# A change to a kernel

A Trainium2 kernel in raw Bass. Each change is traced through the code before it is run; then its result is given, and at the end why.

## The inputs

From the reference program:

~~~python
kernel_name = 'mk_seq_postln_d2_jaxref_r4_d88a14'
~~~

The reference program's inputs, by name, type and shape:

~~~text
L0_attn_x: float32 [4, 2048, 256]
L0_attn_Wq: float32 [256, 256]
L0_attn_bq: float32 [256]
L0_attn_Wk: float32 [256, 256]
L0_attn_bk: float32 [256]
L0_attn_Wv: float32 [256, 256]
L0_attn_bv: float32 [256]
L0_attn_Wo: float32 [256, 256]
L0_attn_bo: float32 [256]
L0_attn_orf: float32 [64, 16]
L0_ffn_w_gate: float32 [704, 256]
L0_ffn_w_up: float32 [704, 256]
L0_ffn_w_down: float32 [256, 704]
L1_attn_wq: float32 [256, 256]
L1_attn_wk_a: float32 [64, 256]
L1_attn_wk_b: float32 [256, 64]
L1_attn_wv_a: float32 [64, 256]
L1_attn_wv_b: float32 [256, 64]
L1_attn_wo: float32 [256, 256]
L1_ffn_w_router: float32 [256, 8]
L1_ffn_wi: float32 [8, 256, 1024]
L1_ffn_wo: float32 [8, 1024, 256]
~~~

## The kernel

This version passes the check below. Parts that the changes do not touch are left out, as marked.

~~~python
from contextlib import ExitStack
import numpy as np
import concourse.bass as bass
from concourse import mybir
F32 = mybir.dt.float32
BF16 = mybir.dt.bfloat16
I32 = mybir.dt.int32
U32 = mybir.dt.uint32
ALU = mybir.AluOpType
ACT = mybir.ActivationFunctionType
AX = mybir.AxisListType.X
P = 128
NT = 64
D = 256
CH = 16
EPS_LN = 1e-5
# ... lines 17 to 22 left out
class Queue:
    def __init__(self, sem):
        self.sem, self.items = sem, []
    def do(self, fn):
        d = Done(self.sem)
        self.items.append((fn, d))
        return d
    def wait(self, *dones):
        for d in dones:
            if d is not None:
                d.needed = True
                self.items.append((None, d))
    def number(self):
        n = 0
        for fn, d in self.items:
            if fn is not None and d.needed and d.sem is self.sem:
                n += 1
                d.value = n
    def emit(self, eng):
        seen = {}
        for fn, d in self.items:
            if fn is None:
# ... lines 45 to 47 left out
            else:
                ins = fn(eng)
                if d.sem is not self.sem:
                    ins.then_inc(d.sem, 16)
                elif d.needed:
                    ins.then_inc(d.sem, 1)
class Dmas:
    def __init__(self, queue, sems):
        self.queue, self.sems, self.n, self.last = queue, sems, 0, [None] * len(sems)
    def start(self, fn):
# ... lines 58 to 60 left out
        if self.last[i] is not None:
# ... lines 62 to 64 left out
        self.queue.items.append((fn, d))
# ... lines 66 to 72 left out
def program(nc, t, ctx):
    def sb(name, shape, dt=F32):
        return ctx.enter_context(nc.sbuf_tensor(name, shape, dt))
    def sem(name):
        return ctx.enter_context(nc.semaphore(name))
    def dram(name, shape, dt=F32):
        return nc.dram_tensor(name, shape, dt, kind="Internal").ap()
    PE, AC, VE, PO, SP = (Queue(sem(n)) for n in ("s_pe", "s_act", "s_dve", "s_pool", "s_sp"))
    dma = Dmas(SP, [sem(f"s_d{i}") for i in range(24)])
# ... lines 82 to 97 stand in the diff
        w = (w + 7) // 8 * 8
        v = arena[:, top[0]:top[0] + w]
        top[0] += w
        assert top[0] <= ARENA, top[0]
        if dt != F32:
            v = v.bitcast(dt)
        v = v[:, 0:n]
        if len(shape) == 3:
            v = v.rearrange("p (a b) -> p a b", a=shape[1])
        elif len(shape) == 4:
            v = v.rearrange("p (a b c) -> p a b c", a=shape[1], b=shape[2])
        elif len(shape) == 5:
            v = v.rearrange("p (a b c d) -> p a b c d", a=shape[1], b=shape[2], c=shape[3])
        return v
    def load(dst, src):
        return dma.start(lambda e: e.dma_start(dst, src))
    def copy(q, dst, src):
        if q is AC:
            return AC.do(lambda e: e.activation(dst, src, ACT.Copy))
        return q.do(lambda e: e.tensor_copy(dst, src))
    def mm(out, a, b, start=True, stop=True, skip=False):
        return PE.do(lambda e: e.matmul(out, a, b, start=start, stop=stop, skip_group_check=skip))
    def tr(out, a, n=P):
        return PE.do(lambda e: e.transpose(out, a, ident[0:n, 0:n]))
    def tt(q, out, a, b, op):
        return q.do(lambda e: e.tensor_tensor(out, a, b, op))
    def ts(q, out, a, s1, s2, op0, op1=None):
        if op1 is None:
            return q.do(lambda e: e.tensor_scalar(out, a, s1, None, op0))
        return q.do(lambda e: e.tensor_scalar(out, a, s1, s2, op0, op1))
    def stt(out, a, s, b, op0, op1):
        return VE.do(lambda e: e.scalar_tensor_tensor(out=out, in0=a, scalar=s, in1=b, op0=op0, op1=op1))
    def red(out, a, op, **k):
        return VE.do(lambda e: e.tensor_reduce(out, a, AX, op, **k))
    def act(out, a, f, bias=0.0, scale=1.0):
        return AC.do(lambda e: e.activation(out, a, f, bias=bias, scale=scale))
    ready = {}
# ... lines 135 to 146 stand in the diff
        for j in range(4):
# ... lines 148 to 163 stand in the diff
    def quant(x, n, sc, rs, xn, c, done, split=True, out=None):
        b = n // 16
        blk = lambda v: v.rearrange("p (b k) -> p b k", k=16)
        wide = lambda v: v.unsqueeze(2).to_broadcast([P, b, 16])
        VE.wait(*done)
        d = red(rs, blk(x), ALU.max, apply_absolute_value=True)
        VE.wait(d)
        d = ts(VE, sc, rs, 1.0 / 6.0, 1e-12, ALU.mult, ALU.max)
        VE.wait(d)
        d = VE.do(lambda e: e.reciprocal(rs, sc))
        VE.wait(d)
        d = ts(VE, rs, rs, 1.0 - 2.0 ** -24, None, ALU.mult)
        VE.wait(d)
        d = tt(VE, blk(xn), blk(x), wide(rs), ALU.mult)
        VE.wait(d)
        d = ts(VE, c.bitcast(I32), xn.bitcast(I32), 0x7F800000, None, ALU.bitwise_and)
        VE.wait(d)
        d = ts(VE, c, c, 1.0, MAGIC, ALU.max, ALU.mult)
        q = PO if split else VE
        q.wait(d)
        d = tt(q, xn, xn, c, ALU.add)
        q.wait(d)
        d = tt(q, xn, xn, c, ALU.subtract)
        VE.wait(d)
        out = xn if out is None else out
        return tt(VE, blk(out), blk(xn), wide(sc), ALU.mult)
# ... lines 190 to 192 left out
    mark0 = top[0]
# ... lines 194 to 198 left out
    zero = VE.do(lambda e: e.memset(W[:, :], 0.0))
    for name, dst in (("wg", wgT), ("wu", wuT), ("wd", wdT)):
        SP.wait(zero if name == "wg" else q)
        if name == "wd":
            d = [load(W[:, 0:1408].rearrange("p (a b) -> p a b", a=2), t["wd"].rearrange("(a p) b -> p a b", p=P))]
        else:
            d = [load(W[:, 0:1280].rearrange("p (a b) -> p a b", a=5), t[name][0:640, :].rearrange("(a p) b -> p a b", p=P)),
                 load(W[0:64, 1280:1536], t[name][640:704, :])]
        q = quant(W[:, :], 1536, wsc, wrs, wxn, wc, d + ([last_tr] if last_tr else []), split=False)
        PE.wait(q, ready["ident"])
        for a in range(6):
# ... lines 210 to 213 left out
            for kt in range(2):
                o = bk[0:n, kt * P:(kt + 1) * P] if name == "wd" else bk[:, kt * P:kt * P + n]
                src = wxn[:, kt * 704 + a * P:kt * 704 + a * P + n] if name == "wd" else wxn[0:n, a * 256 + kt * P:a * 256 + (kt + 1) * P]
                last_tr = PE.do(lambda e, o=o, src=src, k=(P if name == "wd" else n): e.transpose(o, src, ident[0:k, 0:k]))
            AC.wait(last_tr)
            if name == "wd":
                evs.append(copy(AC, dst[0:n, a, :], bk[0:n, 0:256]))
            else:
                evs.append(copy(AC, dst[:, :, a * P:a * P + n], bk[:, 0:256].rearrange("p (k n) -> p k n", k=2)[:, :, 0:n]))
    ready["w4"] = evs[-1]
    bfree = [[evs[-2]], [evs[-1]]] + [[] for _ in range(6)]
    top[0] = mark0
    SP.wait(last_tr)
    PO.wait(last_tr)
# ... lines 228 to 230 left out
    wl = {n: load(WT[n].rearrange("p a b -> p (a b)"), t[f"W{n}T"]) for n in "kvqo"}
    bqk = {n: take([P, 2]) for n in "qk"}
    bl = {n: load(bqk[n], t["b" + n]) for n in "qk"}
# ... lines 234 to 238 left out
    SP.wait(z)
# ... lines 240 to 254 left out
    aT = [take([P, 2, 512]) for _ in range(2)]
    xl = []
    for C in range(CH):
        xl.append(load(X[:, 4 * C:4 * C + 4, :], t["x"][512 * C:512 * C + 512, :].rearrange("(a p) d -> p a d", p=P)))
    xo = []
    for C in range(CH):
        PO.wait(xl[C], bl["o"])
# ... lines 262 to 270 left out
    def fetch(C):
        i = nx[0] % 3
        nx[0] += 1
        SP.wait(*xT_free[i])
        return i, load(xT[i].rearrange("p a b -> p (a b)"), t["xT"][C, :, :])
    def project(w, xi, xd):
        i = nq[0] % 2
        nq[0] += 1
        PE.wait(wl[w], xd)
        e = []
        for ht in range(2):
            PE.wait(*bfree[ht])
# ... lines 283 to 287 left out
        PO.wait(*e, *q2_free[i])
# ... lines 289 to 295 left out
    final0 = []
    for n, (kind, C) in enumerate(order):
        if n + 2 < len(order):
            pass
        xi, xd = pend.pop(0)
        c = C % 4
        if kind == "k":
# ... lines 303 to 314 left out
            def kv(j, f, pd):
                PE.wait(pd, ev[j])
# ... lines 317 to 324 left out
            for j in range(4):
                bb = 2 + 2 * (j % 2)
                PE.wait(*e, s, wb, nl, *bfree[bb])
                for ht in range(2):
                    mm(bank(bb + ht), qT[i][:, ht, j * P:(j + 1) * P], Wblk, True, False)
                    d = mm(bank(bb + ht), q2[i][:, ht, j * P:(j + 1) * P], nblk, False, True)
# ... lines 331 to 336 left out
                PO.wait(a)
                a = ts(PO, phi[f], phi[f], 1e-6, 0.125, ALU.add, ALU.mult)
# ... lines 339 to 343 left out
            if c == 3:
                VE.wait(dk, kz, *kv_free)
                src = bank(7)[:, 0:264].rearrange("p (a b) -> p a b", a=8)
                copy(VE, kvV[0:64, :, 0:16], src[0:64, :, 0:16])
                copy(VE, kvV[64:128, :, 16:32], src[64:128, :, 16:32])
                copy(VE, kvD[0:64, :, 0:16], src[0:64, :, 32:33].to_broadcast([64, 8, 16]))
                kvd = copy(VE, kvD[64:128, :, 16:32], src[64:128, :, 32:33].to_broadcast([64, 8, 16]))
                bfree[7] = [kvd]
        else:
            i, e, s, last = project("q", xi, xd)
            xT_free[xi] = [last]
            for ht in range(2):
                ds = []
                PE.wait(*e, s, wb, nl)
                for j in range(4):
                    PE.wait(*bfree[2 + j])
                    r = slice(32 * j, 32 * j + 32)
                    mm(bank(2 + j), Wblk[r, P * j:P * j + P], qT[i][r, ht, :], True, False)
                for j in range(4):
                    r = slice(32 * j, 32 * j + 32)
                    ds.append(mm(bank(2 + j), nblk[r, P * j:P * j + P], q2[i][r, ht, :], False, True))
                pq = phq[ht]
                adds = []
                for g in range(2):
                    AC.wait(ds[2 * g + 1], *phq_free[ht])
                    a = act(pq[:, 2 * g:2 * g + 2, :].rearrange("p a b -> p (a b)"), bank(2 + 2 * g, 2), ACT.Exp)
                    bfree[2 + 2 * g] = bfree[3 + 2 * g] = [a]
                    PO.wait(a)
                    v = pq[:, 2 * g:2 * g + 2, :]
                    adds.append(ts(PO, v, v, 1e-6, 0.125, ALU.add, ALU.mult))
                PE.wait(*adds, kvd, *bfree[6], *bfree[7])
                for j in range(4):
                    r = slice(32 * j, 32 * j + 32)
                    mm(bank(7)[r, :], kvD[:, 4 * ht + j, :], pq[:, j, :])
                d1 = PE.items[-1][1]
                for j in range(4):
                    r = slice(32 * j, 32 * j + 32)
                    d = mm(bank(6)[r, :], kvV[:, 4 * ht + j, :], pq[:, j, :])
                phq_free[ht] = [d]
                VE.wait(d1, *rB_free)
                a = VE.do(lambda e: e.reciprocal(rB, bank(7)))
                bfree[7] = [a]
                VE.wait(a, d, *aT_free[C % 2])
                at = tt(VE, aT[C % 2][:, ht, :], bank(6), rB, ALU.mult)
# ... lines 388 to 391 left out
            wr = []
            for j in range(4):
                bb = j % 2
                PE.wait(at, wl["o"], *bfree[bb])
                for k in range(2):
                    d = mm(bank(bb)[:, 0:256], aT[C % 2][:, k, j * P:(j + 1) * P], WT["o"][:, k, :], k == 0, k == 1)
                T = 4 * C + j
                VE.wait(d, xo[C])
# ... lines 400 to 407 stand in the diff
    s0 = [PE.items[-1][1], final0[-1][-1], kvd]
    NB = 3
    xq = [take([P, 256]) for _ in range(NB)]
    xc = [take([P, 256]) for _ in range(NB)]
    xs = [[take([P, 16]) for _ in range(2)] for _ in range(NB)]
    xqT = [take([P, 2, P]) for _ in range(2)]
    sg = [take([P, 704]) for _ in range(2)]
    hh = [take([P, 704]) for _ in range(NB)]
    hn = [take([P, 704]) for _ in range(NB)]
    hc = [take([P, 704]) for _ in range(NB)]
    hs = [[take([P, 44]) for _ in range(2)] for _ in range(NB)]
    hT = [take([P, 6, P]) for _ in range(2)]
    for q in (AC, VE, PO, PE):
        q.wait(*s0)
    xq_free, hn_free = [[] for _ in range(NB)], [[] for _ in range(NB)]
# ... lines 423 to 425 left out
    def quant_x(T):
        i = T % NB
        return quant(X[:, T, :], 256, xs[i][0], xs[i][1], xq[i], xc[i], final0[T // 4] + xq_free[i])
    def up(T, xd):
        i, b = T % NB, T % 2
        PE.wait(xd, *bfree[6])
        for k in range(2):
            d = tr(bank(6)[:, k * P:(k + 1) * P], xq[i][:, k * P:(k + 1) * P])
        xq_free[i] = [d]
        AC.wait(d, *xqT_free[b])
        a = copy(AC, xqT[b], bank(6)[:, 0:256].rearrange("p (a b) -> p a b", a=2))
        bfree[6] = [a]
        PE.wait(a, ready["w4"])
        for w, b0 in ((wgT, 0), (wuT, 2)):
            PE.wait(*bfree[b0], *bfree[b0 + 1])
            for k in range(2):
                for n in range(2):
                    d = mm(bank(b0 + n)[:, 0:352], xqT[b][:, k, :], w[:, k, n * 352:(n + 1) * 352], k == 0, k == 1)
# ... lines 444 to 451 left out
        h = tt(VE, hh[i].rearrange("p (a b) -> p a b", a=2), v, sg[b].rearrange("p (a b) -> p a b", a=2), ALU.mult)
        bfree[2] = bfree[3] = [h]
# ... lines 454 to 458 left out
    def down(T, qd):
        i, b = T % NB, T % 2
        PE.wait(qd, *bfree[4], *bfree[5])
        for g in range(2):
            for k in range(3):
                kk = 3 * g + k
                n = 64 if kk == 5 else P
                d = PE.do(lambda e, g=g, k=k, kk=kk, n=n: e.transpose(bank(4 + g)[0:n, k * P:(k + 1) * P],
                                                                     hn[i][:, kk * P:kk * P + n], ident[:, :]))
            if g == 0:
                AC.wait(d, *hT_free[b])
                a = copy(AC, hT[b][:, 0:3, :].rearrange("p a b -> p (a b)"), bank(4)[:, 0:384])
                bfree[4] = [a]
            else:
                AC.wait(d)
                a1 = copy(AC, hT[b][:, 3:5, :].rearrange("p a b -> p (a b)"), bank(5)[:, 0:256])
                a2 = copy(AC, hT[b][0:64, 5, :], bank(5)[0:64, 256:384])
                bfree[5] = [a2]
        hn_free[i] = [d]
        PE.wait(a, a1, a2, *bfree[7])
        for k in range(6):
            n = 64 if k == 5 else P
            d = mm(bank(7)[:, 0:256], hT[b][0:n, k, :], wdT[0:n, k, :], k == 0, k == 5)
        hT_free[b] = [d]
        VE.wait(d)
        w = tt(VE, X[:, T, :], bank(7)[:, 0:256], X[:, T, :], ALU.add)
# ... lines 485 to 490 stand in the diff
        if T + 2 < NT:
            xds[T + 2] = quant_x(T + 2)
        if T < NT:
            hds[T] = up(T, xds[T])
        if 0 <= T - 1 < NT:
            qds[T - 1] = quant_h(T - 1, hds[T - 1])
        if 0 <= T - 2:
# ... lines 498 to 520 stand in the diff
    mrow = take([P, 2, P], BF16)
# ... lines 522 to 543 stand in the diff
            d = mm(bank(0)[:, 256 * k + P * o:256 * k + P * o + P], wq1[:, o, k * P:(k + 1) * P], rot[:, o, :])
    for o in range(2):
        dk_ = mm(bank(1)[0:64, P * o:P * o + P], wkb[:, o, :], rot[:, o, :])
    AC.wait(d)
# ... lines 548 to 653 stand in the diff
        AC.wait(d, *mrow_free)
        a = copy(AC, mrow[0:64, 0, :], bank(bb)[0:64, 0:P])
        VE.wait(a)
        r = tt(VE, mres[0:64, :], bank(bb)[0:64, 0:P], mrow[0:64, 0, :], ALU.subtract)
        bfree[bb] = [r]
        VE.wait(r)
# ... lines 660 to 686 stand in the diff
            if u == 0:
                PE.wait(*rows, ones_d)
            PE.wait(*bfree[b0])
            for i in range(2):
                s = slots[2 * hp + i]
                d = mm(bank(b0 + i), KS[0:98, s, kt * P:(kt + 1) * P], QS[0:98, s, qc * 512:(qc + 1) * 512])
            f = nu[0] % 4
            nu[0] += 1
            AC.wait(d, *PBF[f])
            a = act(Pb[f], bank(b0, 2), ACT.Exp, scale=0.25)
# ... lines 697 to 709 stand in the diff
                fb, ab = exps.pop(u)
                PE.wait(aa, ab, vd)
                if kt == 0:
# ... lines 713 to 793 stand in the diff
    gk = take([P, 2, 64])
    mk = take([P, 2, 64, 8])
    M = take([P, 16, 2, 32], BF16)
    tot = take([P, 1024])
    inc = take([P, 1024])
    pos = take([P, 1024])
    slotf = take([P, 2, 64])
    sloti = take([P, 2, 64], U32)
    zt = take([P, 5120])
# ... lines 803 to 830 stand in the diff
    AC.wait(c1)
    c1 = act(pr, L, ACT.Exp)
    VE.wait(c1)
    c1 = red(m1, pr, ALU.add)
    VE.wait(c1)
    c1 = VE.do(lambda e: e.reciprocal(m1, m1))
    VE.wait(c1)
    c1 = tt(VE, pr, pr, bc8(m1), ALU.mult)
    for k in range(2):
        VE.wait(c1)
        c1 = red(gk[:, k, :], pr, ALU.max)
        VE.wait(c1)
        c1 = tt(VE, tmp, pr, bc8(gk[:, k, :]), ALU.is_equal)
        VE.wait(c1)
        c1 = stt(tmp.rearrange("p a b -> p (a b)"), tmp.rearrange("p a b -> p (a b)"), -8.0,
                 iot[:, 0, :, :].rearrange("p a b -> p (a b)"), ALU.mult, ALU.add)
        VE.wait(c1)
        c1 = red(m1, tmp, ALU.min)
        VE.wait(c1)
        c1 = tt(VE, mk[:, k, :, :], tmp, bc8(m1), ALU.is_equal)
        VE.wait(c1)
        for g in range(2):
            cM = copy(VE, M[:, 8 * g:8 * g + 8, k, :].rearrange("p e t -> p t e"), mk[:, k, 32 * g:32 * g + 32, :])
        if k == 0:
            c1 = stt(pr.rearrange("p a b -> p (a b)"), mk[:, k, :, :].rearrange("p a b -> p (a b)"), -2.0,
                     pr.rearrange("p a b -> p (a b)"), ALU.mult, ALU.add)
    PE.wait(cM, tb)
    Mf = M.rearrange("p a b c -> p (a b c)")
    for i in range(2):
        mm(bank(4 + i), trib[:, P:2 * P], Mf[:, 512 * i:512 * i + 512])
    for i in range(2):
        d = mm(bank(6 + i), trib[:, 0:P], Mf[:, 512 * i:512 * i + 512])
    VE.wait(d)
    c1 = copy(VE, tot, bank(4, 2))
    VE.wait(c1)
    c1 = VE.do(lambda e: e.tensor_tensor_scan(out=inc, data0=seg, data1=tot, initial=0.0, op0=ALU.mult, op1=ALU.add))
    VE.wait(c1)
    c1 = tt(VE, inc, inc, tot, ALU.subtract)
    VE.wait(c1)
    c1 = tt(VE, pos, bank(6, 2), inc, ALU.add)
    VE.wait(c1)
    c1 = ts(VE, inc, pos, float(CAP), 1e5, ALU.is_ge, ALU.mult)
    VE.wait(c1)
    c1 = tt(VE, pos, pos, inc, ALU.add)
    pos5 = pos.rearrange("p (a k c) -> p a k c", a=16, k=2)
    for k in range(2):
        VE.wait(c1)
        for g in range(2):
            c1 = tt(VE, tmp[:, 32 * g:32 * g + 32, :], pos5[:, 8 * g:8 * g + 8, k, :].rearrange("p e t -> p t e"),
                    iot[:, 1, 32 * g:32 * g + 32, :], ALU.add)
        VE.wait(c1)
        c1 = tt(VE, tmp, tmp, mk[:, k, :, :], ALU.mult)
        VE.wait(c1)
# ... lines 884 to 890 stand in the diff
            disp.append(pdma.start(lambda e, T=T, k=k: e.indirect_dma_start(
                out=xin[:, :], out_offset=bass.IndirectOffsetOnAxis(ap=sloti[:, k, T:T + 1], axis=0),
                in_=X[:, T, :], in_offset=None, bounds_check=SLOTS - 1, oob_is_err=False)))
    top[0] -= 5120
    wi = [take([P, 2, 1024]) for _ in range(2)]
    wo = [take([P, 8, 256]) for _ in range(2)]
    xr = [take([P, 3, 256]) for _ in range(2)]
    xrT = [take([P, 2, 320]) for _ in range(2)]
    h3 = [take([P, 8, 320]) for _ in range(2)]
    er = [take([P, 3, 256]) for _ in range(2)]
    yb = [take([P, 256]) for _ in range(8)]
    wfree, hfree, xrfree, xrTfree, erfree = [[], []], [[], []], [[], []], [[], []], [[], []]
    SP.wait(zl)
    SEGS = [(0, 128), (128, 128), (256, 64)]
    wloads = {}
    def wload(e_):
        i = e_ % 2
        SP.wait(*wfree[i])
        wloads[e_] = [load(wi[i].rearrange("p a b -> p (a b)"), t["wi"][e_, :, :]),
                      load(wo[i].rearrange("p a b -> p (a b)"), t["wo2"][e_, :, :])]
    wload(0)
    wload(1)
    SP.wait(*disp)
    eod = []
    bfree = [[] for _ in range(8)]
    for b_ in range(4, 8):
        bfree[b_] = [c1]
    for e_ in range(8):
        i = e_ % 2
        SP.wait(*xrfree[i])
        base = 320 * e_
        d1 = [load(xr[i][:, 0:2, :], xin[base:base + 256, :].rearrange("(a p) d -> p a d", p=P)),
              load(xr[i][0:64, 2, :], xin[base + 256:base + 320, :])]
        PE.wait(*d1)
        for k in range(2):
            PE.wait(*bfree[k])
            for s, (o, n) in enumerate(SEGS):
                d = tr(bank(k)[:, o:o + n], xr[i][0:n, s, k * P:(k + 1) * P], n)
            VE.wait(d, *xrTfree[i])
            a = copy(VE, xrT[i][:, k, :], bank(k)[:, 0:320])
# ... lines 931 to 934 left out
        for f in range(8):
            bb = 2 + f % 3
            PE.wait(*bfree[bb])
            for k in range(2):
                d = mm(bank(bb)[:, 0:320], wi[i][:, k, f * P:(f + 1) * P], xrT[i][:, k, :], k == 0, k == 1)
# ... lines 940 to 943 left out
            else:
                a = ts(VE, h3[i][:, f, :], bank(bb)[:, 0:320], 0.0, None, ALU.max)
            bfree[bb] = [a]
            ha.append(a)
        xrTfree[i] = [d]
        PE.wait(*ha)
        for s, (o, n) in enumerate(SEGS):
            bb = 5 + s
            PE.wait(*bfree[bb])
            for f in range(8):
                d = mm(bank(bb)[0:n, 0:256], h3[i][:, f, o:o + n], wo[i][:, f, :], f == 0, f == 7)
            AC.wait(d, *erfree[i])
            a = copy(AC, er[i][0:n, s, :], bank(bb)[0:n, 0:256])
# ... lines 957 to 959 left out
        SP.wait(a)
        erfree[i] = [load(eo[base:base + 256, :].rearrange("(a p) d -> p a d", p=P), er[i][:, 0:2, :]),
                     load(eo[base + 256:base + 320, :], er[i][0:64, 2, :])]
        eod += erfree[i]
        if e_ + 2 < 8:
            wload(e_ + 2)
    PO.wait(*eod)
    yfree = [[] for _ in range(8)]
# ... lines 968 to 974 stand in the diff
            n += 1
            PO.wait(*yfree[i])
            z = PO.do(lambda e, i=i: e.memset(yb[i], 0.0))
            PO.wait(z)
            gd = pdma.start(lambda e, T=T, k=k, i=i: e.indirect_dma_start(
                out=yb[i], out_offset=None, in_=eo[:, :],
                in_offset=bass.IndirectOffsetOnAxis(ap=sloti[:, k, T:T + 1], axis=0),
                bounds_check=SLOTS - 1, oob_is_err=False))
            VE.wait(gd)
            w = stt(X[:, T, :], yb[i], gk[:, k, T:T + 1], X[:, T, :], ALU.mult, ALU.add)
# ... lines 985 to 992 stand in the diff
    pdma.drain()
    for q in (PE, AC, VE, PO, SP):
        q.number()
    block = ctx.enter_context(nc.Block())
    @block.tensor
    def _(eng):
        PE.emit(eng)
    @block.scalar
    def _(eng):
        AC.emit(eng)
    @block.vector
    def _(eng):
        VE.emit(eng)
    @block.gpsimd
    def _(eng):
        PO.emit(eng)
    @block.sync
    def _(eng):
        SP.emit(eng)
def layout(inputs):
    f = lambda a: np.ascontiguousarray(np.asarray(a))
    x = np.asarray(inputs["L0_attn_x"]).reshape(8192, D)
    a = {"x": f(x), "xT": f(x.reshape(CH, 512, 2, P).transpose(0, 3, 2, 1).reshape(CH, P, 1024))}
    kt = lambda w, n: f(np.asarray(w).T.reshape(-1, P, n).transpose(1, 0, 2).reshape(P, -1))
    for n in "qkvo":
        a[f"W{n}T"] = kt(inputs[f"L0_attn_W{n}"], D)
    for n in "qk":
        a[f"b{n}"] = f(np.asarray(inputs[f"L0_attn_b{n}"]).reshape(2, P).T)
    for n in "vo":
        a[f"b{n}"] = f(np.broadcast_to(np.asarray(inputs[f"L0_attn_b{n}"]).reshape(1, D), (P, D)))
# ... lines 1023 to 1026 left out
    a["wq1"] = f(np.asarray(inputs["L1_attn_wq"]).reshape(2, P, D).transpose(1, 0, 2).reshape(P, -1))
    a["wkvaT"] = kt(np.concatenate([np.asarray(inputs["L1_attn_wk_a"]), np.asarray(inputs["L1_attn_wv_a"])], 0), P)
    a["wkb"] = f(np.asarray(inputs["L1_attn_wk_b"]).reshape(2, P, 64).transpose(1, 0, 2).reshape(P, -1))
    a["wvbT"] = f(np.asarray(inputs["L1_attn_wv_b"]).T)
    a["wo1T"] = kt(inputs["L1_attn_wo"], D)
    a["wr"] = f(np.asarray(inputs["L1_ffn_w_router"]).reshape(2, P, 8).transpose(1, 0, 2).reshape(P, 16))
    a["wi"] = f(np.asarray(inputs["L1_ffn_wi"]).reshape(8, 2, P, 1024).transpose(0, 2, 1, 3).reshape(8, P, 2048))
    a["wo2"] = f(np.asarray(inputs["L1_ffn_wo"]).reshape(8, 8, P, D).transpose(0, 2, 1, 3).reshape(8, P, 2048))
# ... lines 1035 to 1050 left out
    a["rot"] = f(r.transpose(1, 0, 2).reshape(P, 256))
# ... lines 1052 to 1056 left out
    a["sel"] = s
    tri = np.zeros((P, 256), np.float32)
    tri[:, 0:128] = np.triu(np.ones((P, P)), 1)
    tri[:, 128:] = 1.0
    a["tri"] = tri
# ... lines 1062 to 1079 left out
~~~

## The check

Each version is built for the chip and then run in the instruction-level simulator with its race detector on. The run must end, and the outputs must be finite and agree with the reference within bounds. A version can fail by a data race, a semaphore race, a deadlock, NaN or inf, wrong values, a read of memory that it has not written, or a refusal by the build. The simulator fills memory that was never written with NaN and refuses most reads of bytes that still belong to an earlier tile. The race detector takes semaphore waits and drains, with what follows from them, as order. Queue order serves between TensorE's matmuls and transposes, except in the row-tile case below; on another engine it does not order a compute instruction's write after an earlier compute instruction's read, whatever the distance. It also counts as data races, when nothing orders them, two engines on one PSUM bank and 32-partition quadrant, reads included; two matmuls from different row tiles of one tiling mode into one bank and quadrant; and two Pool instructions in which different Q7 cores both read or both write the same 16 partitions, the cores being counted from each operand's start partition. A wait on an engine's compute instruction covers its earlier compute instructions. Most reads of SBUF or PSUM bytes last written under another tensor's name are refused, padding included.

## Change 1, to the kernel above

~~~diff
--- before.py
+++ after.py
@@ -82,16 +82,17 @@
     pdma = Dmas(PO, [sem(f"s_g{i}") for i in range(16)])
     ps = ctx.enter_context(nc.psum_tensor("ps", [P, 4096], F32))
     bank = lambda i, n=1: ps[:, 512 * i:512 * (i + n)]
-    X = sb("X", [P, NT, D])
     ident = sb("identity", [P, P])
     stat = sb("stat", [P, 8, 4, 6])
     mv = sb("mv", [P, 8, 4, 2])
     vpe = sb("vpe", [P, 8, 4])
     rstd = sb("rstd", [P, 8, 4])
     nhalf = sb("nhalf", [P, 4])
-    ARENA = 36200
+    ARENA = 52200
     arena = sb("arena", [P, ARENA])
-    top = [0]
+    X = arena[:, 0:NT * D].rearrange("p (a b) -> p a b", a=NT)
+    L = sb("L", [P, 64, 8])[:, :, :]
+    top = [NT * D]
     def take(shape, dt=F32):
         n = int(np.prod(shape[1:]))
         w = n if dt in (F32, I32, U32) else (n + 1) // 2
@@ -135,12 +136,12 @@
     ready["ident"] = load(ident[:, :], t["ident"])
     ready["nhalf"] = PO.do(lambda e: e.memset(nhalf[:, :], -0.5))
     ln_n = [0]
-    def norm_stats(T0, written):
+    def norm_stats(v, written):
         i = ln_n[0] % 8
         ln_n[0] += 1
         VE.wait(*written)
         for j in range(4):
-            src = X[:, T0 + j, :]
+            src = v[:, j, :]
             dst = stat[:, i, j, :]
             s = VE.do(lambda e, src=src, dst=dst: e.bn_stats(dst, src))
         VE.wait(s)
@@ -148,16 +149,16 @@
             dst, src = mv[:, i, j, :], stat[:, i, j, :]
             a = VE.do(lambda e, src=src, dst=dst: e.bn_aggr(dst, src))
         PO.wait(a, ready["nhalf"])
-        v = ts(PO, vpe[:, i, :], mv[:, i, :, 1], EPS_LN, None, ALU.add)
-        PO.wait(v)
+        vp = ts(PO, vpe[:, i, :], mv[:, i, :, 1], EPS_LN, None, ALU.add)
+        PO.wait(vp)
         r = tt(PO, rstd[:, i, :], vpe[:, i, :], nhalf[:, :], ALU.pow)
         return i, r
-    def norm_apply(T0, i, r, q=None, outs=None):
+    def norm_apply(v, i, r, q=None):
         q = q or VE
         q.wait(r)
         d = []
         for j in range(4):
-            dst = X[:, T0 + j, :]
+            dst = v[:, j, :]
             m, s = mv[:, i, j, 0:1], rstd[:, i, j:j + 1]
             d.append(q.do(lambda e, dst=dst, m=m, s=s: e.tensor_scalar(dst, dst, m, s, ALU.subtract, ALU.mult)))
         return d
@@ -400,8 +401,8 @@
                 wr.append(tt(VE, X[:, T, :], bank(bb)[:, 0:256], X[:, T, :], ALU.add))
                 bfree[bb] = [wr[-1]]
             aT_free[C % 2] = [d]
-            ii, r = norm_stats(4 * C, wr)
-            final0.append(norm_apply(4 * C, ii, r))
+            xv = X[:, 4 * C:4 * C + 4, :]
+            final0.append(norm_apply(xv, *norm_stats(xv, wr)))
         if n + 2 < len(order):
             pend.append(fetch(order[n + 2][1]))
     top[0] = mark0
@@ -485,6 +486,8 @@
         bfree[7] = [w]
         return w
     final1 = []
+    stored1 = []
+    x1d = dram("x1d", (8192, D))
     xds = {0: quant_x(0), 1: quant_x(1)}
     hds, qds, wrs_ = {}, {}, {}
     for T in range(NT + 2):
@@ -498,23 +501,28 @@
             wrs_[T - 2] = down(T - 2, qds[T - 2])
             if (T - 2) % 4 == 3:
                 T0 = T - 5
-                ii, r = norm_stats(T0, [wrs_[T0 + k] for k in range(4)])
-                final1.append(norm_apply(T0, ii, r))
+                xv = X[:, T0:T0 + 4, :]
+                f = norm_apply(xv, *norm_stats(xv, [wrs_[T0 + k] for k in range(4)]))
+                SP.wait(*f)
+                stored1.append(load(x1d[P * T0:P * T0 + 512, :].rearrange("(a p) d -> p a d", p=P), xv))
+                final1.append(f)
     top[0] = 0
     s1 = [PE.items[-1][1], final1[-1][-1], bfree[5][0], bfree[0][0]]
     for q in (AC, VE, PO, PE, SP):
-        q.wait(*s1)
-    qp = dram("qp", (4, 3, 2, P, 2048), BF16)
-    kp = dram("kp", (4, 3, 2, P, 2048), BF16)
+        q.wait(*s1, *stored1)
+    x2d = dram("x2d", (8192, D))
+    qd = dram("qd", (4, 6, 256, 2048), BF16)
+    kd = dram("kd", (4, 6, 256, 2048), BF16)
     wqR = take([P, 2, 256])
     wkaT = take([P, 2, P])
     wkR = take([P, 256])
     wvb = take([P, 256])
     wo1 = take([P, 2, 256])
+    wr8 = take([P, 2, 8])
     sel = take([P, 68])
     QS = take([P, 8, 2048], BF16)
     KS = take([P, 8, 2048], BF16)
-    VA = take([P, 16, 16, 32])
+    VA = [take([P, 16, 16, 32]) for _ in range(2)]
     Pb = [take([P, 1024]) for _ in range(4)]
     mx4 = take([P, 64, 4])
     mxr = take([P, 64])
@@ -522,22 +530,23 @@
     mres = take([P, P])
     Ob = take([P, 512])
     den = take([P, 16])
-    mark2 = top[0]
     at2 = take([P, 16, 256])
-    top[0] = mark2
+    xc2 = take([P, 4, 256])
     x2T = take([P, 2, 512])
     lat = take([P, 512])
     parts = take([P, 3, 2, 512], BF16)
     pres = take([P, 2, 512])
-    top[0] = mark2 + 4096
+    eb = take([P, 4, 256])
     aT2 = take([P, 2, P])
-    rot = arena[:, mark2:mark2 + 256].rearrange("p (a b) -> p a b", a=2)
-    wq1 = arena[:, mark2 + 256:mark2 + 768].rearrange("p (a b) -> p a b", a=2)
-    wkb = arena[:, mark2 + 768:mark2 + 896].rearrange("p (a b) -> p a b", a=2)
-    l1 = [load(rot.rearrange("p a b -> p (a b)"), t["rot"]), load(wq1.rearrange("p a b -> p (a b)"), t["wq1"]),
-          load(wkb.rearrange("p a b -> p (a b)"), t["wkb"])]
+    rT2 = take([P, 2, P])
+    rot = eb[:, 0, :].rearrange("p (a b) -> p a b", a=2)
+    wq1 = eb[:, 1:3, :]
+    wkb = eb[:, 3, 0:128].rearrange("p (a b) -> p a b", a=2)
+    l1 = [load(eb[:, 0, :], t["rot"]), load(wq1.rearrange("p a b -> p (a b)"), t["wq1"]),
+          load(eb[:, 3, 0:128], t["wkb"])]
     l2 = [load(wkaT.rearrange("p a b -> p (a b)"), t["wkvaT"]), load(wvb[64:128, :], t["wvbT"]),
-          load(wo1.rearrange("p a b -> p (a b)"), t["wo1T"]), load(sel, t["sel"])]
+          load(wo1.rearrange("p a b -> p (a b)"), t["wo1T"]), load(sel, t["sel"]),
+          load(wr8.rearrange("p a b -> p (a b)"), t["wr"])]
     PE.wait(*l1)
     for k in range(2):
         for o in range(2):
@@ -548,106 +557,122 @@
     wq_d = copy(AC, wqR.rearrange("p a b -> p (a b)"), bank(0))
     AC.wait(dk_)
     wk_d = copy(AC, wkR[0:64, :], bank(1)[0:64, 0:256])
-    setup2 = [wq_d, wk_d]
     bfree = [[wq_d], [wk_d]] + [[] for _ in range(6)]
-    VE.do(lambda e: e.memset(VA, 1.0))
+    for v in VA:
+        VE.do(lambda e, v=v: e.memset(v, 1.0))
     ones_d = VE.do(lambda e: e.memset(KS[96:98, :, :], 1.0))
     PBF = [[] for _ in range(4)]
     slot_free = [[] for _ in range(8)]
-    final2 = []
-    at_free = []
-    VA_free = []
-    mrow_free = []
-    Ob_free = []
+    final2, stored2 = [], []
+    VA_free = [[ones_d], [ones_d]]
+    mrow_free, Ob_free, at2_free = [], [], []
     nu = [0]
-    def prep(b):
-        nonlocal VA_free
-        st = []
-        x2_free, lat_free, parts_free, pres_free = list(at_free) + setup2, [], [], []
+    pf = {"xc": [], "x2": [], "lat": [], "parts": [], "pres": [], "eb": [dk_, d], "aT": [], "rT": []}
+    prepared = {}
+    def prep(b, bks):
+        st, n = [], 0
+        def nb():
+            nonlocal n
+            n += 1
+            bb = bks[n % len(bks)]
+            PE.wait(*bfree[bb])
+            return bb
         for c in range(4):
             C = 4 * b + c
-            PE.wait(*final1[C])
+            SP.wait(*pf["xc"])
+            xd = load(xc2, x1d[512 * C:512 * C + 512, :].rearrange("(a p) d -> p a d", p=P))
+            yield
+            PE.wait(xd)
             for k in range(2):
-                PE.wait(*bfree[k])
+                bb = nb()
                 for j in range(4):
-                    d = tr(bank(k)[:, j * P:(j + 1) * P], X[:, 4 * C + j, k * P:(k + 1) * P])
-                AC.wait(d, *x2_free)
-                e = copy(AC, x2T[:, k, :], bank(k))
-                bfree[k] = [e]
-            PE.wait(e, *l2, *bfree[2])
+                    d = tr(bank(bb)[:, j * P:(j + 1) * P], xc2[:, j, k * P:(k + 1) * P])
+                AC.wait(d, *pf["x2"])
+                e = copy(AC, x2T[:, k, :], bank(bb))
+                bfree[bb] = [e]
+                yield
+            pf["xc"] = [d]
+            PE.wait(e, *l2)
+            bb = nb()
             for k in range(2):
-                d = mm(bank(2), wkaT[:, k, :], x2T[:, k, :], k == 0, k == 1)
-            AC.wait(d, *lat_free)
-            la = copy(AC, lat, bank(2))
-            bfree[2] = [la]
-            for w, dr in (("q", qp), ("k", kp)):
+                d = mm(bank(bb), wkaT[:, k, :], x2T[:, k, :], k == 0, k == 1)
+            AC.wait(d, *pf["lat"])
+            la = copy(AC, lat, bank(bb))
+            bfree[bb] = [la]
+            yield
+            for w, dr in (("q", qd), ("k", kd)):
+                rs = []
                 for ht in range(2):
-                    bb = 3 + ht
-                    PE.wait(setup2[0], setup2[1], *bfree[bb])
+                    PE.wait(wq_d, wk_d)
+                    bb = nb()
                     if w == "q":
                         for k in range(2):
                             d = mm(bank(bb), wqR[:, k, ht * P:(ht + 1) * P], x2T[:, k, :], k == 0, k == 1)
-                        x2_free = [d]
+                        pf["x2"] = [d]
                     else:
                         PE.wait(la)
                         d = mm(bank(bb), wkR[0:64, ht * P:(ht + 1) * P], lat[0:64, :])
-                    AC.wait(d, *parts_free)
+                    AC.wait(d, *pf["parts"])
                     a = copy(AC, parts[:, 0, ht, :], bank(bb))
-                    VE.wait(a, *pres_free)
+                    VE.wait(a, *pf["pres"])
                     r = tt(VE, pres[:, ht, :], bank(bb), parts[:, 0, ht, :], ALU.subtract)
                     bfree[bb] = [r]
-                    PO.wait(r)
+                    rs.append(r)
+                    yield
+                for ht in range(2):
+                    PO.wait(rs[ht])
                     m = copy(PO, parts[:, 1, ht, :], pres[:, ht, :])
                     PO.wait(m)
                     l = tt(PO, parts[:, 2, ht, :], pres[:, ht, :], parts[:, 1, ht, :], ALU.subtract)
-                pres_free = [l]
+                pf["pres"] = [l]
                 SP.wait(l, a)
-                parts_free = []
-                for i in range(3):
-                    for ht in range(2):
-                        parts_free.append(load(dr[b, i, ht, :, 512 * c:512 * c + 512], parts[:, i, ht, :]))
-                st += parts_free
+                pf["parts"] = []
+                for n_, i in enumerate((0, 1, 2, 0, 1, 0) if w == "q" else (0, 0, 0, 1, 1, 2)):
+                    dst = dr[b, n_, :, 512 * c:512 * c + 512].rearrange("(a p) t -> p a t", p=P)
+                    pf["parts"].append(load(dst, parts[:, i, :, :]))
+                st += pf["parts"]
+                yield
             for j in range(4):
-                PE.wait(la, *bfree[5])
-                d = mm(bank(5)[:, 0:256], lat[64:128, j * P:(j + 1) * P], wvb[64:128, :])
-                VE.wait(d, *VA_free)
-                v = copy(VE, VA[:, 4 * c + j, :, 0:16], bank(5)[:, 0:256].rearrange("p (a b) -> p a b", a=16))
-                bfree[5] = [v]
-            lat_free = [d]
-        return st, v, d
+                PE.wait(la)
+                bb = nb()
+                d = mm(bank(bb)[:, 0:256], lat[64:128, j * P:(j + 1) * P], wvb[64:128, :])
+                VE.wait(d, *VA_free[b % 2])
+                v = copy(VE, VA[b % 2][:, 4 * c + j, :, 0:16], bank(bb)[:, 0:256].rearrange("p (a b) -> p a b", a=16))
+                bfree[bb] = [v]
+                if j % 2:
+                    yield
+            pf["lat"] = [d]
+        prepared[b] = (st, v)
     def fetch_heads(b, g, st):
         ld = []
         SP.wait(*st)
-        for hh_ in range(4):
-            h = 4 * g + hh_
+        for i in range(4):
+            h = 4 * g + i
             s = h % 8
-            ht, r = h // 8, 16 * (h % 8)
             SP.wait(*slot_free[s])
-            one = []
-            for n, (a, k) in enumerate(zip((0, 1, 2, 0, 1, 0), (0, 0, 0, 1, 1, 2))):
-                one.append(load(QS[16 * n:16 * n + 16, s, :], qp[b, a, ht, r:r + 16, :]))
-                one.append(load(KS[16 * n:16 * n + 16, s, :], kp[b, k, ht, r:r + 16, :]))
-            ld.append(one)
+            ld.append([load(QS[0:96, s, :], qd[b, :, 16 * h:16 * h + 16, :]),
+                       load(KS[0:96, s, :], kd[b, :, 16 * h:16 * h + 16, :])])
         return ld
     def max_units(b, g, ld, bks):
         nonlocal mrow_free
         n = 0
-        for hh_ in range(4):
-            s = (4 * g + hh_) % 8
+        for i in range(4):
+            s = (4 * g + i) % 8
             for qt in range(16):
                 for kc in range(4):
                     bb = bks[n % len(bks)]
                     if qt == 0 and kc == 0:
-                        PE.wait(*ld[hh_])
+                        PE.wait(*ld[i])
                     PE.wait(*bfree[bb])
                     d = mm(bank(bb), QS[0:96, s, qt * P:(qt + 1) * P], KS[0:96, s, kc * 512:(kc + 1) * 512])
                     VE.wait(d)
-                    r = red(mx4[:, hh_ * 16 + qt, kc:kc + 1], bank(bb), ALU.max)
+                    r = red(mx4[:, i * 16 + qt, kc:kc + 1], bank(bb), ALU.max)
                     bfree[bb] = [r]
                     n += 1
                     yield None
         VE.wait(r)
         r = red(mxr, mx4, ALU.max, negate=True)
+        yield None
         bb = bks[0]
         PE.wait(r, *bfree[bb])
         d = tr(bank(bb)[0:64, 0:P], mxr)
@@ -660,27 +685,85 @@
         m = copy(VE, mrow[0:64, 1, :], mres[0:64, :])
         SP.wait(m)
         out = []
-        for hh_ in range(4):
-            s = (4 * g + hh_) % 8
-            for i in range(2):
-                out.append(load(QS[96 + i:97 + i, s, :], mrow[16 * hh_:16 * hh_ + 16, i, :]))
+        for i in range(4):
+            s = (4 * g + i) % 8
+            for k in range(2):
+                out.append(load(QS[96 + k:97 + k, s, :], mrow[16 * i:16 * i + 16, k, :]))
         mrow_free = list(out)
         yield out
-    def drive(gen, k):
-        r = None
-        for _ in range(k):
-            if gen is None:
-                return None
-            r = next(gen)
-            if r is not None:
-                return r
-        return r
-    def attend(b, g, rows, vd, gen):
+    def finish(b, w):
+        nonlocal at2_free
+        for q4 in range(4):
+            T0 = 16 * b + 4 * q4
+            SP.wait(*pf["eb"])
+            ed = load(eb, x1d[P * T0:P * T0 + 512, :].rearrange("(a p) d -> p a d", p=P))
+            wr = []
+            for j in range(4):
+                T = 4 * q4 + j
+                PE.wait(w, *bfree[5])
+                for k in range(2):
+                    d = tr(bank(5)[:, k * P:(k + 1) * P], at2[:, T, k * P:(k + 1) * P])
+                AC.wait(d, *pf["aT"])
+                a = copy(AC, aT2.rearrange("p a b -> p (a b)"), bank(5)[:, 0:256])
+                bfree[5] = [a]
+                at2_free = [d]
+                yield
+                PE.wait(a, *bfree[5])
+                for k in range(2):
+                    d = mm(bank(5)[:, 0:256], aT2[:, k, :], wo1[:, k, :], k == 0, k == 1)
+                pf["aT"] = [d]
+                VE.wait(d, ed)
+                wr.append(tt(VE, eb[:, j, :], bank(5)[:, 0:256], eb[:, j, :], ALU.add))
+                bfree[5] = [wr[-1]]
+                yield
+            st = norm_stats(eb, wr)
+            yield
+            yield
+            f = norm_apply(eb, *st)
+            final2.append(f)
+            SP.wait(*f)
+            sd = load(x2d[P * T0:P * T0 + 512, :].rearrange("(a p) d -> p a d", p=P), eb)
+            stored2.append(sd)
+            yield
+            for j in range(4):
+                PE.wait(*f, *bfree[5])
+                for k in range(2):
+                    d = tr(bank(5)[:, k * P:(k + 1) * P], eb[:, j, k * P:(k + 1) * P])
+                AC.wait(d, *pf["rT"])
+                a = copy(AC, rT2.rearrange("p a b -> p (a b)"), bank(5)[:, 0:256])
+                bfree[5] = [a]
+                yield
+                PE.wait(a, *bfree[5])
+                for k in range(2):
+                    dd = mm(bank(5)[:, 0:8], rT2[:, k, :], wr8[:, k, :], k == 0, k == 1)
+                pf["rT"] = [dd]
+                VE.wait(dd)
+                c = copy(VE, L[:, T0 + j, :], bank(5)[:, 0:8])
+                bfree[5] = [c]
+                yield
+            pf["eb"] = [sd, d]
+        ready["L"] = c
+    bg = []
+    def background():
+        while bg:
+            try:
+                next(bg[0])
+                return
+            except StopIteration:
+                bg.pop(0)
+    def attend(b, g, rows, gen):
         nonlocal Ob_free
         slots = [(4 * g + i) % 8 for i in range(4)]
+        vd = prepared[b][1]
         got = None
         units = [(qc, kt, hp) for qc in range(4) for kt in range(16) for hp in range(2)]
         exps = {}
+        tail = []
+        def more(k=1):
+            nonlocal got
+            for _ in range(k):
+                if gen is not None and got is None:
+                    got = next(gen)
         def scores(u):
             qc, kt, hp = units[u]
             b0 = 2 * (nu[0] % 2)
@@ -697,13 +780,36 @@
             bfree[b0] = bfree[b0 + 1] = [a]
             exps[u] = (f, a)
             return d
+        def close(qc):
+            nonlocal Ob_free
+            VE.wait(bfree4[0], *Ob_free)
+            o = copy(VE, Ob, bank(4))
+            bfree[4] = [o]
+            yield
+            PE.wait(o, *l2, *bfree[5])
+            for i in range(4):
+                d = mm(bank(5)[:, 68 * i:68 * i + 68], Ob[:, i * P:(i + 1) * P], sel)
+            Ob_free = [d]
+            v = bank(5)[:, 0:272].rearrange("p (a b) -> p a b", a=4)
+            VE.wait(d)
+            r = VE.do(lambda e: e.reciprocal(den.rearrange("p (a b) -> p a b", a=4), v[:, :, 64:68]))
+            VE.wait(r, *at2_free)
+            for i in range(4):
+                w = tt(VE, at2[:, 4 * qc + i, 64 * g:64 * g + 64].rearrange("p (a b) -> p a b", a=4),
+                       v[:, i, 0:64].rearrange("p (a b) -> p a b", a=4),
+                       den[:, 4 * i:4 * i + 4].unsqueeze(2).to_broadcast([P, 4, 16]), ALU.mult)
+            bfree[5] = [w]
+            done.append(w)
+        bfree4 = [None]
+        done = []
+        closing = None
         sc_last = scores(0)
         sc_last = scores(1)
         for u in range(128):
+            more(1)
             if u + 2 < 128:
                 sc_last = scores(u + 2)
-            if got is None:
-                got = drive(gen, 2)
+            more(1)
             qc, kt, hp = units[u]
             if hp == 1:
                 fa, aa = exps.pop(u - 1)
@@ -713,81 +819,67 @@
                     PE.wait(*bfree[4])
                 for i in range(4):
                     src = Pb[(fa, fb)[i // 2]][:, 512 * (i % 2):512 * (i % 2) + 512]
-                    d = mm(bank(4)[32 * i:32 * i + 32, :], VA[:, kt, 4 * g + i, :], src, kt == 0, kt == 15)
+                    d = mm(bank(4)[32 * i:32 * i + 32, :], VA[b % 2][:, kt, 4 * g + i, :], src, kt == 0, kt == 15)
                 PBF[fa] = [d]
                 PBF[fb] = [d]
                 if kt == 15:
-                    VE.wait(d, *Ob_free)
-                    o = copy(VE, Ob, bank(4))
-                    bfree[4] = [o]
-                    PE.wait(o, *l2, *bfree[5])
-                    for i in range(4):
-                        d = mm(bank(5)[:, 68 * i:68 * i + 68], Ob[:, i * P:(i + 1) * P], sel)
-                    Ob_free = [d]
-                    v = bank(5)[:, 0:272].rearrange("p (a b) -> p a b", a=4)
-                    VE.wait(d)
-                    r = VE.do(lambda e: e.reciprocal(den.rearrange("p (a b) -> p a b", a=4), v[:, :, 64:68]))
-                    VE.wait(r)
-                    for i in range(4):
-                        w = tt(VE, at2[:, 4 * qc + i, 64 * g:64 * g + 64].rearrange("p (a b) -> p a b", a=4),
-                               v[:, i, 0:64].rearrange("p (a b) -> p a b", a=4),
-                               den[:, 4 * i:4 * i + 4].unsqueeze(2).to_broadcast([P, 4, 16]), ALU.mult)
-                    bfree[5] = [w]
+                    bfree4[0] = d
+                    closing = close(qc)
+                    next(closing)
+                elif closing is not None:
+                    for _ in closing:
+                        pass
+                    closing = None
+                if u % 8 == 7:
+                    more(2)
+            elif u % 8 in (2, 6) or (u % 4 == 0 and g < 3):
+                background()
+        for _ in closing:
+            pass
         for s in slots:
             slot_free[s] = [sc_last]
+        VA_free[b % 2] = [d]
         while gen is not None and got is None:
-            got = drive(gen, 1)
-        return got, w, d
-    aT2_free = []
-    for b in range(4):
-        st, vd, pd = prep(b)
-        lds = {0: fetch_heads(b, 0, st), 1: fetch_heads(b, 1, [])}
-        gen = max_units(b, 0, lds[0], [6, 7])
-        rows = None
-        while rows is None:
-            rows = drive(gen, 1)
-        VE.wait(*st)
-        for g in range(4):
-            gen = max_units(b, g + 1, lds[g + 1], [6, 7]) if g < 3 else None
-            rows, w, d = attend(b, g, rows, vd, gen)
-            if g + 2 < 4:
-                lds[g + 2] = fetch_heads(b, g + 2, [])
-        VA_free = [d, *PBF[0]]
-        wr = []
-        for T in range(16):
-            bb = T % 2
-            PE.wait(w, *bfree[bb])
-            for k in range(2):
-                d = tr(bank(bb)[:, k * P:(k + 1) * P], at2[:, T, k * P:(k + 1) * P])
-            AC.wait(d, *aT2_free)
-            a = copy(AC, aT2.rearrange("p a b -> p (a b)"), bank(bb)[:, 0:256])
-            bfree[bb] = [a]
-            PE.wait(a, *bfree[2 + bb])
-            for k in range(2):
-                d = mm(bank(2 + bb)[:, 0:256], aT2[:, k, :], wo1[:, k, :], k == 0, k == 1)
-            aT2_free = [d]
-            VE.wait(d)
-            xx = X[:, 16 * b + T, :]
-            wr.append(tt(VE, xx, bank(2 + bb)[:, 0:256], xx, ALU.add))
-            bfree[2 + bb] = [wr[-1]]
-            if T % 4 == 3:
-                T0 = 16 * b + T - 3
-                ii, r = norm_stats(T0, wr[-4:])
-                final2.append(norm_apply(T0, ii, r))
-        at_free = [d]
+            got = next(gen)
+        return got, done[-1]
+    for _ in prep(0, [0, 1, 2, 3, 5]):
+        pass
+    lds = {(0, 0): fetch_heads(0, 0, prepared[0][0]), (0, 1): fetch_heads(0, 1, [])}
+    gen = max_units(0, 0, lds[0, 0], [6, 7])
+    rows = None
+    while rows is None:
+        rows = next(gen)
+    groups = [(b, g) for b in range(4) for g in range(4)]
+    for n, (b, g) in enumerate(groups):
+        gen = None
+        if g == 0 and b < 3:
+            bg.append(prep(b + 1, [5]))
+        if n + 1 < 16:
+            gen = max_units(*groups[n + 1], lds[groups[n + 1]], [6, 7])
+        rows, w = attend(b, g, rows, gen)
+        if n + 2 < 16:
+            nb_, ng = groups[n + 2]
+            if ng == 0:
+                while bg:
+                    background()
+            lds[nb_, ng] = fetch_heads(nb_, ng, prepared[nb_][0])
+        if g == 3:
+            bg.append(finish(b, w))
+    while bg:
+        background()
     top[0] = 0
-    s2 = [PE.items[-1][1], final2[-1][-1], AC.items[-1][1]]
+    s2 = [PE.items[-1][1], final2[-1][-1], AC.items[-1][1], ready["L"]]
     for q in (AC, VE, PO, PE, SP):
         q.wait(*s2)
+    SP.wait(*stored2)
+    X = take([P, NT, D])
+    xld = [load(X[:, 4 * c:4 * c + 4, :], x2d[512 * c:512 * c + 512, :].rearrange("(a p) d -> p a d", p=P)) for c in range(CH)]
     xin = dram("xin", (SLOTS, D))
     eo = dram("eo", (SLOTS, D))
-    wr8 = take([P, 2, 8])
     tri = take([P, 256])
     trib = take([P, 256], BF16)
     seg = take([P, 1024])
     iot = take([P, 3, 64, 8])
-    x3T = [take([P, 2, P]) for _ in range(2)]
-    L = take([P, 64, 8])
     pr = take([P, 64, 8])
     tmp = take([P, 64, 8])
     m1 = take([P, 64])
@@ -803,28 +895,12 @@
     zd = VE.do(lambda e: e.memset(zt, 0.0))
     SP.wait(zd)
     zl = load(xin.rearrange("(p a) d -> p (a d)", p=P), zt)
-    lr = [load(wr8.rearrange("p a b -> p (a b)"), t["wr"]), load(tri, t["tri"]), load(seg, t["seg"]),
+    lr = [load(tri, t["tri"]), load(seg, t["seg"]),
           load(iot.rearrange("p a b c -> p (a b c)"), t["iot"])]
     VE.wait(*lr)
     tb = copy(VE, trib, tri)
     bfree = [[] for _ in range(8)]
-    x3f = [[], []]
-    for T in range(NT):
-        bb = T % 2
-        PE.wait(*final2[T // 4], *bfree[bb])
-        for k in range(2):
-            d = tr(bank(bb)[:, k * P:(k + 1) * P], X[:, T, k * P:(k + 1) * P])
-        AC.wait(d, *x3f[bb])
-        a = copy(AC, x3T[bb].rearrange("p a b -> p (a b)"), bank(bb)[:, 0:256])
-        bfree[bb] = [a]
-        PE.wait(a, *lr)
-        for k in range(2):
-            d = mm(bank(2)[:, 8 * T:8 * T + 8], x3T[bb][:, k, :], wr8[:, k, :], k == 0, k == 1)
-        x3f[bb] = [d]
     bc8 = lambda v: v.unsqueeze(2).to_broadcast([P, 64, 8])
-    VE.wait(d)
-    c1 = copy(VE, L, bank(2).rearrange("p (a b) -> p a b", a=64))
-    VE.wait(c1)
     c1 = red(m1, L, ALU.max)
     VE.wait(c1)
     c1 = tt(VE, L, L, bc8(m1), ALU.subtract)
@@ -884,7 +960,7 @@
         c1 = red(slotf[:, k, :], tmp, ALU.add)
     VE.wait(c1)
     c1 = copy(VE, sloti, slotf)
-    PO.wait(c1, zl)
+    PO.wait(c1, zl, *xld)
     disp = []
     for T in range(NT):
         for k in range(2):
@@ -968,7 +1044,7 @@
     n = 0
     wr = []
     outs = []
-    VE.wait(*disp)
+    VE.wait(*disp, *xld)
     for T in range(NT):
         for k in range(2):
             i = n % 8
@@ -985,8 +1061,8 @@
             yfree[i] = [w]
             VE.wait(w)
         if T % 4 == 3:
-            ii, r = norm_stats(T - 3, [w])
-            f = norm_apply(T - 3, ii, r)
+            xv = X[:, T - 3:T + 1, :]
+            f = norm_apply(xv, *norm_stats(xv, [w]))
             SP.wait(*f)
             outs.append(load(t["out"][P * (T - 3):P * (T + 1), :].rearrange("(a p) d -> p a d", p=P), X[:, T - 3:T + 1, :]))
     dma.drain()
~~~

### Trace

1. Hunks in order.
 - X becomes words 0..16383 of `arena`; ARENA goes 36200 to 52200, new `L`, `top=[16384]`.
 - `norm_stats`/`norm_apply` take a view.
 - The FFN tail stores X to `x1d`.
 - Attention buffers are re-laid from word 0; VA is doubled; `qd`/`kd` hold six expanded parts.
 - `prep`, `finish` and `close` become generators sharing bank 5; `max_units` keeps banks 6,7 and scores 0..3.
 - The driver loop covers 16 groups with `bg`.
 - X is reloaded from `x2d`; the router block moves into `finish`, writing `L`.

2. SBUF total. 52200·4 = 208800; ident 512, stat 768, mv 256, vpe 128, rstd 128, nhalf 16, L 2048: sum 212656 bytes. The Trainium skill gives 224 KiB less 16 KiB of scratch, about 208 KiB. Of about 212,800 usable bytes, only about 150 remain. It fits, narrowly.

3. Arena sums. Attention: weights with wr8 and sel (68 rounded to 72) 1880; QS and KS 16384, at 18264; VA 16384, at 34648; Pb 4096, at 38744; mx4, mxr, mrow, mres, Ob, den to 39848; at2 to 43944; xc2, x2T, lat, parts, pres to 49064; eb, aT2, rT2 to 50600. Below 52200. MoE: X 16384 plus tables gives 25408, zt to 30528; after `top[0] -= 5120`, 19712 more gives 45120. The early phases have 35816 words instead of 36200; their full list is left out, so that total cannot be formed. The FFN takes printed come to about 12k words beyond the weights.

4. Reuse of X's bytes. Are attention weights loaded over X before its store ends? `SP.wait(*f)` precedes each store, and `q.wait(*s1, *stored1)` covers all five queues. Closed. Rebinding `X = take(...)` matters for late lambdas such as `in_=X[:, T, :]`, but `top[0] = 0` gives the same words.

5. Part layout. Stores put parts (0,1,2,0,1,0) for q and (0,0,0,1,1,2) for k at `dr[b, n_, ...]`, rows a·128+p. The load takes `qd[b, :, 16*h:16*h+16, :]`, [6,16,2048], into `QS[0:96, s, :]`. Partition 16n+r gets part n, row 16h+r, exactly the old layout, since 128·ht+16·(h%8)=16h. Are unequal shapes accepted? The kept load of `mrow[16*i:16*i+16, k, :]`, [16,128], into `QS[96 + k:97 + k, s, :]`, [1,2048], is already unequal. The destination stays a plain [96,2048] pattern with partitions on dim 0, as the skill's DMA page demands.

6. `prep` chain. AC writes `parts[:,0,ht]` after `*pf["parts"]`; VE subtracts after a; PO works after `rs[ht]`; SP stores after `l, a`. The next AC write waits for all six stores, which wait for l, which follows both VE reads. pres waits `[l]`; x2T waits the last q matmul (the lat matmul is earlier on PE); lat waits the last wvb matmul; xc2 waits the last transpose. GpSimd touches only SBUF. The K=64 matmuls on row tiles 0 and 64 into one bank are separated by `PE.wait(*bfree[bb])`, whose reader waited for the first matmul.

7. Bank 5 shared by `prep(b+1,[5])`, `finish` and `close`. Can a yield fall between a write and its read being traced? Each section runs wait, matmul, evacuation, `bfree[5] = [...]`, then yield; the second half of `close` has no yield. After `finish`'s first yield, `PE.wait(a, *bfree[5])` is taken afresh. No overlap.

8. First scores after `prep(0, [0,1,2,3,5])`. Scores wait only `bfree[b0]` yet write b0+1. At u=0 `PE.wait(*rows, ones_d)` stands first; rows follow m on VE and the mrow copy on AC, each later than every bank evacuation in prep. That orders banks 1 and 3. Later only the two-bank exp reads those pairs.

9. at2, the most delicate reuse: `finish(b)` reads it while `attend(b+1,0)` overwrites it. `at2_free` is sampled when traced, so every transpose must be traced before the matching write. After group (b,2) `while bg` empties the list; finish(b) is appended after (b,3), before prep(b+2), so it is first. At g=0 every even u calls `background()`. Per q4 finish yields 8 + 2 + 1 + 8 = 19 times, with its four at2 transposes before yields 1,3,5,7.
 - qc=0: second half of close at u=33, after 17 calls; token 3 read at call 7.
 - qc=1: u=65, 33 calls; token 7 at call 26.
 - qc=2: u=97, 49 calls; token 11 at call 45.
 - qc=3: after the loop, 64 calls (u=0..126); token 15 at call 58+6=64.
 The last is exact: u=126 is traced before `for _ in closing`. `VE.wait(r, *at2_free)` then names the newest transpose and covers earlier ones.

10. Remaining attention reuse. den's write waits the sel matmul, which waited `bfree[5]`, whose chain includes the previous w. Ob waits `Ob_free`, set by the second half two units after each close (for qc=3, right after the loop), well before the next at +32. Bank 4 is set free in the first half before the next kt==0. VA[(b+1)%2] waits the last AV matmul of batch b-1. Slots: fetch of group n+2 follows attend n, with `slot_free[s] = [sc_last]`; prepared[b+1] exists because bg was drained. max_units needs 256 steps plus the tail; more() gives 256+32, and a closing while finishes any rest.

11. `finish` and eb. Its first load waits `[dk_, d]`, the setup matmuls reading rot, wq1, wkb; later ones wait `[sd, d]`, store and last transpose. VE adds after ed; apply after the rstd chain. Two yields between stats and apply cannot let another norm_stats in, as only bg[0] runs. wr8 arrives through l2, waited by PE in prep.

12. Router tail. `L[:, T0 + j, :]` covers all 64 tokens under its own name. The removed `VE.wait(c1)` is replaced by `ready["L"]` in s2, waited by VE. The removed `PE.wait(*final2...)` went with its matmuls. X loads wait s2 and stored2; dispatch has `PO.wait(c1, zl, *xld)`, and combine has `VE.wait(*disp, *xld)`. Rows loads read from mrow were waited by PE, so no DMA remains over the reused words. Deadlock: each printed wait names something traced earlier, so trace order is itself a valid execution.

13. Weighing. No fault was met. The riskiest new access is the write of at2 for qc=3 of a new batch; it is saved by the 64th background call and `VE.wait(r, *at2_free)`. Lesser risks are the narrow margin of SBUF and the unequal-shape head load. The forecast is a pass.

Verdict before the run: it passes the check (chance of passing: 83 in 100).

### Result

The version passed the check.

## Why change 1 passed

A near version failed with a data race:

~~~text
RaceCondition: Single-core race (core 0)
WRITE(arena) without proper synchronization with prior op READ(arena) that updates s_d8 to 64, but this WRITE only waited on s_d8 >= 48. The prior op is SDMA packets on HWDGE queue of SP (qSPDynamicHW) engines 0,1,2,3,4,5,6,7,8,9,10,11,12,13,14,15 (#80 on engine 0).
Prior Instruction I-47697 :  SP DMACopy wait:S[s_d8]>=48 out=[dt.float32@x1d_set+1179648:[[256, 128], [32768, 4], [1, 256]]] in=[dt.float32@arena_set+9216:[[52200, 128], [256, 4], [1, 256]]] queue=qSPDynamicHW mode=Copy oob_is_err=True cce_op=AluOpType.bypass single_packet=False ant_dge_precooked=True  update:S[s_d8]+=16
[cut]
~~~

From that version to this one:

~~~diff
--- before.py
+++ after.py
@@ -509,7 +509,6 @@
     top[0] = 0
     s1 = [PE.items[-1][1], final1[-1][-1], bfree[5][0], bfree[0][0]]
-    for q in (AC, VE, PO, PE):
-        q.wait(*s1)
-    SP.wait(*s1, *stored1)
+    for q in (AC, VE, PO, PE, SP):
+        q.wait(*s1, *stored1)
     x2d = dram("x2d", (8192, D))
     qd = dram("qd", (4, 6, 256, 2048), BF16)
~~~

The fragile place is the move of X into `arena`. After `top[0] = 0` the attention buffers are laid over the words that the `x1d` stores still read. With the `take` calls as printed, QS covers words 1880 to 10071 and KS 10072 to 18263, while X ends at 16383.

Loads on SP are held by SP's own wait. VE is different: `ones_d = VE.do(lambda e: e.memset(KS[96:98, :, :], 1.0))` depends on no load. It needs VE's own wait, given by `for q in (AC, VE, PO, PE, SP):` with `q.wait(*s1, *stored1)`.

The near version gave `*stored1` to SP only. Its message names a store reading `arena_set+9216`, 1024 words per partition, that brings s_d8 to 64, against a write that had waited only for 48. Those words, 9216 to 10239, are X tiles 36 to 39, the first store whose range enters KS. The writer is cut from the message; it is likely that VE memset.

`s1` holds `final1[-1][-1]`, which shows that X was normalised, not that the stores have read it. The rule, from the Trainium skill's DMA page, is that a DMA is finished for another engine once that engine has waited for its full semaphore count, and that a lower count does not show it.

On a chip. No chip run of this version is shown, and a pass in the simulator leaves that open.

The trace in hindsight. The forecast was right. Step 4 decided it by quoting `q.wait(*s1, *stored1)` for all five queues, though its question concerned weight loads, which SP's wait alone would order; the VE memset of KS was not named. Step 13 ranked at2 riskiest; the counts for it in step 9 (19 yields, 17, 33, 49 and 64 calls) recompute.

The word "token" in steps 9 and 12 is wrong: the index there counts tiles of 128 tokens, 64 tiles in all.

The early-phase total in step 3 rested on left-out lines, and the unequal-shape head load in step 5 on builder behaviour. The pass settles both for this build and simulator, and that the SBUF total of step 2 fits as well.

To carry over. When a buffer stored by DMA is moved into an arena that is then reused, check that every engine writing the reused words waits for the stores themselves, directly or through something that follows such a wait, including memsets that depend on no load; a wait for the producer of the stored data is not enough.
